# A change to a kernel

A Trainium2 kernel in raw Bass. Each change is traced through the code before it is run; then its result is given, and at the end why.

## The inputs

From the reference program:

~~~python
kernel_name = 'mk_gnn_resnorm_d4_gnn_r32_586bf6'
~~~

The reference program's inputs, by name, type and shape:

~~~text
x: float32 [3125, 128]
src: int32 [53125]
dst: int32 [53125]
edge_attr_128: float32 [53125, 128]
L0_gnn_eps1: float32 []
L0_gnn_w1a: float32 [128, 128]
L0_gnn_b1a: float32 [128]
L0_gnn_g1: float32 [128]
L0_gnn_bt1: float32 [128]
L0_gnn_w1b: float32 [128, 128]
L0_gnn_b1b: float32 [128]
L0_gnn_eps2: float32 []
L0_gnn_w2a: float32 [128, 128]
L0_gnn_b2a: float32 [128]
L0_gnn_g2: float32 [128]
L0_gnn_bt2: float32 [128]
L0_gnn_w2b: float32 [128, 128]
L0_gnn_b2b: float32 [128]
L1_gnn_msg_W1: float32 [384, 128]
L1_gnn_msg_b1: float32 [128]
L1_gnn_msg_W2: float32 [128, 128]
L1_gnn_msg_b2: float32 [128]
L1_gnn_upd_W1: float32 [256, 128]
L1_gnn_upd_b1: float32 [128]
L1_gnn_upd_W2: float32 [128, 128]
L1_gnn_upd_b2: float32 [128]
L1_gnn_ln_gamma: float32 [128]
L1_gnn_ln_beta: float32 [128]
L2_gnn_W1: float32 [3, 256, 256]
L2_gnn_b1: float32 [3, 256]
L2_gnn_gamma: float32 [3, 256]
L2_gnn_beta: float32 [3, 256]
L2_gnn_W2: float32 [3, 128, 256]
L2_gnn_b2: float32 [3, 128]
L3_gnn_W1: float32 [128, 128]
L3_gnn_b1: float32 [128]
L3_gnn_W2: float32 [128, 128]
L3_gnn_b2: float32 [128]
~~~

## The kernel

This version passes the check below. Parts that the changes do not touch are left out, as marked.

~~~python
from contextlib import ExitStack
import numpy as np
import concourse.bass as bass
from concourse import mybir
F32 = mybir.dt.float32
I32 = mybir.dt.int32
BF16 = mybir.dt.bfloat16
FP16 = mybir.dt.float16
FP8 = mybir.dt.float8e4
I8 = mybir.dt.int8
I16 = mybir.dt.int16
ALU = mybir.AluOpType
ACT = mybir.ActivationFunctionType
AX = mybir.AxisListType
D = 128
N_NODES = 3125
N_TILES = -(-N_NODES // D)
NP = N_TILES * D
N_EDGES = 53125
GC = 4
GE = GC * D
NG = -(-N_EDGES // GE)
EP = NG * GE
WIN = 64
N_WIN = NP // WIN
UNROLL = 8
# ... lines 27 to 33 stand in the diff
MAX_COUNT = 15
DENSE_BLOCKS = -(-NP // 512)
SPILLS = 5
LAG = 3
EPS = 1e-5
TINY = 1e-30
BYTES_PER_ONE = 512.0
N_LAYERS2 = 3
WIDE_FROM = WIN
HALVES = (slice(0, N_TILES // 2), slice(N_TILES // 2, N_TILES))
FIRST_ENDS = (512, 1024, 1536, 2048, 2432, 2752, NP)
NODES_PER_GROUP = N_NODES * GE / N_EDGES
FIRST_FROM = [-(-b // NODES_PER_GROUP) + 2 for b in FIRST_ENDS[:-1]] + [NG]
FIRST_FROM = [int(g) for g in FIRST_FROM]
FIRST_SPANS = list(zip((0,) + FIRST_ENDS[:-1], FIRST_ENDS))
N_FIRST = len(FIRST_ENDS)
def first_steps():
    last = N_FIRST - 1
    beside = [[] for _ in range(NG)]
    for b in range(last):
        steps = [(b, p, t) for p in (0, 1, 2, None) for t in range(N_TILES)]
        begin, end = FIRST_FROM[b] + 1, min(FIRST_FROM[b + 1] + 1, NG)
        for n, step in enumerate(steps):
            beside[begin + n * (end - begin) // len(steps)].append(step)
    return beside, [(last, p, t) for p in (None, 0, 1, 2) for t in range(N_TILES)]
WEIGHTS, _at = {}, 0
for _n, _w in ([("w1a", 1), ("w1b", 1), ("w2a", 1), ("w2b", 1), ("msg_xs", 1), ("msg_xd", 1), ("msg_e", 1),
                ("msg_2", 1), ("upd_x", 1), ("upd_a", 1), ("upd_2", 1), ("sage1", 1), ("sage2", 1)]
               + [(f"{k}{l}", w) for l in range(N_LAYERS2) for k, w in
                  (("eh", 2), ("ee", 2), ("eo_lo", 1), ("eo_hi", 1))]):
    WEIGHTS[_n] = (_at, _w * D)
    _at += _w * D
W_COLS = _at
COLS = ["b1a", "g1", "bt1", "b1b", "b2a", "g2", "bt2", "b2b", "upd_b1", "upd_b2", "sage_b1", "sage_b2"] + [
    f"{k}{l}{h}" for l in range(N_LAYERS2) for k in ("b", "g", "bt") for h in (0, 1)] + [f"eo_b{l}" for l in range(N_LAYERS2)]
ROWS = ["msg_b1", "msg_b2", "ln_g", "ln_b"]
PRIMED = {"sc_mm": UNROLL, "sq": UNROLL, "ve_mm": E_SLOTS, "ohT": E_SLOTS, "pre": UNROLL, "sc_add": 2,
          "sq_add": 2, "adj_mm": 2 * KEY_SLOTS, "adj_add": 4, "win_out": 2, "win_t": 2}
ONE_BY_ONE = ["consts", "loaded_sp", "loaded_gam", "loaded_late", "setup_to_pe", "setup_to_dve", "lane_set", "loaded_idx", "windows_set",
              "irregular_set", "act_done", "dve_done", "cleared",
              "e_relu", "idx_lo", "idx_hi", "idx_all", "oh_off", "oh_sq", "msg", "tabd_cast", "tabd_rest", "oh", "oh_x", "mm_x", "add_x", "pre_x", "adj_zero", "key_oh", "lane_sq", "lane_oh",
# ... lines 75 to 85 left out
        self.bank, self.mm, self.free, self.out = bank, mm, free, out
# ... lines 87 to 112 left out
        self.add(oh=NG, sc_mm=NG, sc_add=NG, oh_x=NG * (N_WIN - 1), mm_x=NG * (N_WIN - 1), add_x=NG * (N_WIN - 1))
    def windows(self):
        self.add(win_out=NG + 1, win_t=NG + 1, sc_add=LAG)
# ... lines 116 to 123 left out
def build(nc, x_n, x_t, e_t, src_g, idx_g, dst_p, dst_row, src_p, weights, cols, rows, eps, gammas, out):
    with ExitStack() as ctx:
# ... lines 126 to 157 left out
        adj_at_i = sb("adj_at_i", [1, 2 * NG], I32)
# ... lines 159 to 183 left out
        pairs = region.bitcast(I16)[:, :].rearrange("p (t d) -> p t d", t=N_TILES)
# ... lines 185 to 200 left out
        psum = ctx.enter_context(nc.psum_tensor("psum", [D, 8, 512], F32))
        banks, acc_ps, st_ps, x_ps = psum[:, 0:4, :], psum[:, 4:6, :], psum[:, 6, :], psum[:, 7, :]
# ... lines 203 to 211 left out
        key, lane, weight = (flat_n[:, NP + k * NG * GC:NP + (k + 1) * NG * GC] for k in range(3))
        at_ = NP + 3 * NG * GC
        key_no = flat_n[:, at_:at_ + ADJ_COLS // 2].bitcast(FP16)
        at_ += ADJ_COLS // 2
        lane_ring = flat_n[:, at_:at_ + KEY_SLOTS * GC * D // 2].bitcast(BF16).rearrange(
            "p (s c k) -> p s c k", s=KEY_SLOTS, c=GC)
        at_ += KEY_SLOTS * GC * D // 2
        lane_sq = flat_n[:, at_:at_ + GC * D].rearrange("p (s k) -> p s k", s=1)
        assert at_ + GC * D <= 2 * NP
        KEY_WORDS = GC * ADJ_COLS // 2
        key_ring = [a.bitcast(BF16).rearrange("p (c k) -> p c k", c=GC) for a in
                    [scratch[:, k * KEY_WORDS:(k + 1) * KEY_WORDS] for k in range(KEY_SLOTS - 1)]
                    + [deg[:, 1024:1024 + KEY_WORDS]]]
        check_out = scratch[:, 0:NP // 2].bitcast(BF16)
        over_sum = vec[:, 0:N_TILES]
        parts = [flat_a[:, 3 * NP // 2:2 * NP].bitcast(BF16).rearrange("p (t f) -> p t f", f=D),
                 flat_a[:, NP:3 * NP // 2].bitcast(BF16).rearrange("p (t f) -> p t f", f=D), part2[:, :, :]]
        low_diag = oh_wide.rearrange("p c n -> p (c n)")
        m_ring = [m_half[:, j, :, :] for j in range(UNROLL // 2)] + [
            tN[:, j * GC:(j + 1) * GC, :] for j in range(UNROLL // 2)]
        names = list(PRIMED) + ONE_BY_ONE + [f"{k}{j}" for k, n in RINGS.items() for j in range(n)]
        S = {name: ctx.enter_context(nc.semaphore(name)) for name in names}
        def W(name):
            at, width = WEIGHTS[name]
            return w_all[:, at:at + width]
        def col(name):
            i = COLS.index(name)
            return col_all[:, i:i + 1]
        def row(name):
            i = ROWS.index(name)
            return row_all[:, i * D:(i + 1) * D]
        def blocks():
            return [(a, min(a + 512, NP)) for a in range(0, NP, 512)]
        def quads():
            return [(t0, min(4, N_TILES - t0)) for t0 in range(0, N_TILES, 4)]
        def table_quads(width):
            per = 512 // width
            return [(t0, min(per, N_TILES - t0)) for t0 in range(0, N_TILES, per)]
# ... lines 250 to 255 stand in the diff
        dst_i = scratch[:, 2048:2048 + NG * GC].bitcast(I32)
        a0, a1 = acc[:, 0, :], acc[:, 1, :]
        at_tA = NP // GE
        dst_ring = [(tA[:, j * GE:(j + 1) * GE] if j < at_tA else a1[:, (j - at_tA) * GE:(j - at_tA + 1) * GE]).bitcast(I32)
                    for j in range(E_SLOTS)]
        y3 = tN[:, :, 0:D]
        gmm = scratch[:, 512:512 + 4 * NG]
        def at_diag(k):
            return (diag[0:NG, 0:NG], scratch[0:NG, 3000:3000 + NG], a0[0:NG, 0:NG])[k]
        sq_acc = acc[:, 0, 0:GC * 2 * D]
        sums1 = [(a0, D)]
        sums2 = [(a0, D), (a1, D)]
        node_stats = vec[:, N_TILES:N_TILES + 6 * N_BLOCKS]
        msg_col, msg_v, sum_v = chan[:, 30:31], v_cols[:, 0:1], v_cols[:, 1:2]
        chan_of = [chan[:, 2 * k:2 * k + 2] for k in range(10)]
        SG, AB, B1, MEAN, EX2, VAR, CS, SH, LOW, PER = chan_of
        def chan_cols(l):
            return [col_all[:, COLS.index(f"{k}{l}0"):COLS.index(f"{k}{l}0") + 2] for k in ("g", "bt", "b")]
        def window_ps(slot):
            return banks[:, 2 * slot + 1, 0:2 * WIN]
        sq_ps = acc_ps.rearrange("p b f -> p (b f)")
        def edge_ps(j):
            return banks[:, 2 * (j % 2):2 * (j % 2) + 2, :].rearrange("p b f -> p (b f)")
        def count_first(T):
            T.add(key_oh=NG, lane_oh=NG, lane_sq=NG, adj_mm=2 * NG, adj_add=2 * NG)
            T.banks_empty()
        def count_again(T, first=False):
            if first:
                T.add(block_mm=N_FIRST, block_a=N_FIRST, lane_mm=N_FIRST, deg_sum=N_FIRST)
            else:
                T.add(block_mm=DENSE_BLOCKS, block_a=DENSE_A, block_d=DENSE_BLOCKS - DENSE_A)
            T.add(part_cast=6, part_rest=4, again_done=1, again_ready=1, sc_mm=NG, sc_add=NG, oh=NG, cleared=1, oh_x=NG * (N_WIN - 1), mm_x=NG * (N_WIN - 1),
                  add_x=NG * (N_WIN - 1), table_again=16)
            T.ring("slot_in", 16 * TRIPS)
            T.ring("rows_again", 16 * GC * TRIPS)
            T.banks_empty()
        def count_gin(T):
# ... lines 293 to 321 left out
        def act_idx(act, j, trip):
            half = j // (UNROLL // 2)
            act.copy(idx_ring[:, half, :, :].rearrange("p k c -> p (k c)"),
                     idx_all[:, bass.ds(trip * IDX + half * IDX // 2, IDX // 2)]).then_inc(S["idx_hi" if half else "idx_lo"], 1)
        def pool_gather(pool, j, k, table, at, width, sem):
            for c in range(GC):
                pool.indirect_dma_start(m_ring[j][:, c, at:at + width], None, table[:, :],
                                        bass.IndirectOffsetOnAxis(ap=idx_at(j, k)[:, c:c + 1], axis=0)
                                        ).then_inc(S[f"{sem}{j}"], 16)
        def sp_load_idx(sp, T, g, j):
            sp.wait_ge(S["sc_mm"], T["sc_mm"] + g - (UNROLL - 1))
            sp.nop(nofuse=True)
            sp.dma_start(idx_at(j, 0), src_g[bass.ds(g, 1), :, :].rearrange("a p k -> (a p) k")
                         ).then_inc(S[f"slot_in{j}"], 16)
        def sp_load_e(sp, T, g, j, of=None):
# ... lines 337 to 339 left out
            sp.dma_start(e_ring[:, j % E_SLOTS, :], e_t[:, bass.ds(of * GE, GE)]).then_inc(S[f"slot_in{j % E_SLOTS}"], 16)
        def e_value(T, i, j, loads=1):
            return T[f"slot_in{j % E_SLOTS}"] + 16 * loads * (i * (UNROLL // E_SLOTS) + j // E_SLOTS + 1)
        def dve_window_start(dve, g):
            return dve.value_load(w0_i[0:1, bass.ds(g + LAG, 1)], min_val=0, max_val=N_NODES - 1)
        def dve_one_hot(dve, T, g, j):
            dve.wait_ge(S["sc_mm"], T["sc_mm"] + g - (OH_SLOTS - 1))
            dve.tensor_tensor(oh_ring[:, j % OH_SLOTS, :, :], node_no[:, 0:WIN].unsqueeze(1).to_broadcast([D, GC, WIN]),
                              dst_rel[:, bass.ds(g * GC, GC)].unsqueeze(2).to_broadcast([D, GC, WIN]),
                              ALU.is_equal).then_inc(S["oh"], 1)
# ... lines 350 to 358 left out
        def dve_wide(dve, T, wide, g, sums):
            with dve.If(wide > 0):
                with dve.Fori(1, N_WIN) as k:
                    at = g * (N_WIN - 1) + k
                    dve.scalar_tensor_tensor(out=oh_wide, in0=node_no[:, 0:WIN].unsqueeze(1).to_broadcast([D, GC, WIN]),
                                             scalar=win_off[:, bass.ds(k, 1)],
                                             in1=dst_rel[:, bass.ds(g * GC, GC)].unsqueeze(2).to_broadcast([D, GC, WIN]),
                                             op0=ALU.add, op1=ALU.is_equal).then_inc(S["oh_x"], 1)
                    dve.wait_ge(S["mm_x"], T["mm_x"] + at)
                    for h, (array, m) in enumerate(sums):
                        a = array[0:m, bass.ds(k * WIN, WIN)]
# ... lines 370 to 380 left out
        def dve_segment(dve, T, g, slot, sums):
# ... lines 382 to 384 left out
            for h, (array, m) in enumerate(sums):
                a = array[0:m, bass.ds(w0, WIN)]
                add = dve.tensor_tensor(a, a, acc_ps[0:m, slot, h * WIN:(h + 1) * WIN], ALU.add)
# ... lines 388 to 396 left out
        def act_window(act, T, b, slot, halves):
            act.wait_ge(S["sc_mm"], T["sc_mm"] + b)
            act.wait_ge(S["win_t"], T["win_t"] + b - 1)
            act.copy(win_ring[:, slot, 0:halves * D], acc_ps[:, slot, 0:halves * D]).then_inc(S["win_out"], 1)
        def pe_turn_window(pe, T, b, slot, halves):
# ... lines 402 to 404 left out
            for h in range(halves):
                mm = pe.matmul(window_ps(slot)[:, h * WIN:(h + 1) * WIN], win_ring[:, slot, h * D:(h + 1) * D],
                               fold[:, :], start=True, stop=True)
            mm.then_inc(S["win_t"], 1)
        def dve_window(dve, T, a, w0, slot, halves):
            dve.wait_ge(S["win_t"], T["win_t"] + a - (LAG - 2))
            dve.wait_ge(S["sc_add"], T["sc_add"] + a)
            to = acc[:, 0:halves, bass.ds(w0, WIN)]
            dve.tensor_tensor(to, to, window_ps(slot)[:, 0:halves * WIN].rearrange("p (h n) -> p h n", h=halves), ALU.add
                              ).then_inc(S["sc_add"], 1)
        def dense_out(eng, T):
            for b, (lo, hi) in enumerate(blocks()):
# ... lines 417 to 419 left out
                if b % 2 == 1 and eng is nc.vector:
                    eng.wait_ge(S["block_mm"], T["block_mm"] + b + 1)
                    eng.tensor_scalar(a0[:, lo:hi], psum[:, b, 0:hi - lo], BYTES_PER_ONE, None, ALU.mult).then_inc(S["block_d"], 1)
        def norm_plan(T, tables=False, degrees=False):
# ... lines 424 to 441 left out
        def dve_degrees(dve, T, to, v_col):
            for k, (a, b) in zip(T.turns("d" * N_BLOCKS), blocks()):
                dve.wait_ge(S["turn_mm"], k.mm)
                dve.scalar_tensor_tensor(out=to[:, a:b], in0=deg[:, a:b], scalar=v_col, in1=banks[:, k.bank, 0:b - a],
                                         op0=ALU.mult, op1=ALU.add).then_inc(S["turn_dve"], 1)
# ... lines 447 to 451 left out
        def pe_product(pe, turns, terms, blocks_of=None):
            for n_, (k, (a, b)) in enumerate(zip(turns, blocks())):
# ... lines 454 to 457 left out
                for n, (lhs, rhs) in enumerate(terms):
                    mm = pe.matmul(banks[:, k.bank, 0:b - a], lhs, rhs[:, a:b], start=(n == 0), stop=(n == len(terms) - 1))
                mm.then_inc(S["turn_mm"], 1)
        def act_product(act, turns, to, func, bias):
            for k, (a, b) in zip(turns, blocks()):
                act.wait_ge(S["turn_mm"], k.mm)
                act.activation(to[:, a:b], banks[:, k.bank, 0:b - a], func, bias=bias).then_inc(S["turn_act"], 1)
        def pe_block(pe, k, n, terms):
            a, b = blocks()[n]
            for m, (lhs, rhs) in enumerate(terms):
                mm = pe.matmul(banks[:, k.bank, 0:b - a], lhs, rhs[:, a:b], start=(m == 0), stop=(m == len(terms) - 1))
            mm.then_inc(S["turn_mm"], 1)
        def pe_turn_quad(pe, k, n, tile, by=None):
            t0, tiles = quads()[n]
            for q in range(tiles):
                if by is None:
                    mm = pe.transpose(banks[:, k.bank, q * D:(q + 1) * D], tile(t0 + q), ident[:, :])
                else:
                    mm = pe.matmul(banks[:, k.bank, q * D:(q + 1) * D], tile(t0 + q), by, start=True, stop=True)
            mm.then_inc(S["turn_mm"], 1)
        def pe_rows(pe, k, tiles, rhs, width):
            for q, t in enumerate(tiles):
                mm = pe.matmul(banks[:, k.bank, q * width:(q + 1) * width], xT[:, t * D:(t + 1) * D], rhs, start=True, stop=True)
            mm.then_inc(S["turn_mm"], 1)
        def pe_turn_tiles(pe, turns, tile, product=None):
            for n_, (k, (t0, n)) in enumerate(zip(turns, quads())):
# ... lines 484 to 487 left out
                for q in range(n):
                    mm = pe.transpose(banks[:, k.bank, q * D:(q + 1) * D], tile(t0 + q), ident[:, :])
                mm.then_inc(S["turn_mm"], 1)
        def act_empty(act, turns, to, spans):
            for k, (t0, n) in zip(turns, spans):
                if k.out[0] == "turn_act":
                    act.wait_ge(S["turn_mm"], k.mm)
                    act.copy(*to(k.bank, t0, n)).then_inc(S["turn_act"], 1)
        def dve_empty(dve, turns, to, spans):
            for k, (t0, n) in zip(turns, spans):
                if k.out[0] == "turn_dve":
                    dve.wait_ge(S["turn_mm"], k.mm)
                    dve.tensor_copy(*to(k.bank, t0, n)).then_inc(S["turn_dve"], 1)
        def to_nodes(bank, t0, n):
            return tN[:, t0:t0 + n, 0:D], banks[:, bank, 0:n * D].rearrange("p (t f) -> p t f", f=D)
        def to_table(width, at=0):
            def pair(bank, t0, n):
                return tN[:, t0:t0 + n, at:at + width], banks[:, bank, 0:n * width].rearrange("p (t f) -> p t f", f=width)
            return pair
        def wait_turns(eng, turns):
            for name in ("turn_act", "turn_dve"):
                last = [k.out[1] for k in turns if k.out[0] == name]
                if last:
                    eng.wait_ge(S[name], last[-1])
        def pe_table(pe, turns, src, rhs, width, blocks_of=None):
            for k, (t0, n) in zip(turns, table_quads(width)):
# ... lines 514 to 517 left out
                for q in range(n):
                    mm = pe.matmul(banks[:, k.bank, q * width:(q + 1) * width], src[:, (t0 + q) * D:(t0 + q + 1) * D],
# ... lines 520 to 527 left out
                                 tN[:, stored:t0 + n, at:at + width]).then_inc(S["table_w"], 16)
                    stored = t0 + n
        def pe_program(pe):
            T = Tally()
            pe.wait_ge(S["consts"], 8)
            pe.wait_ge(S["setup_to_pe"], 1)
            for h in range(4):
                mm = pe.transpose(x_ps[0:NG, h * D:(h + 1) * D], gmm[:, h * NG:(h + 1) * NG], ident[:, :])
            mm.then_inc(S["setup_to_dve"], 1)
            pe.wait_ge(S["setup_to_pe"], 2)
            pe.matmul(x_ps[:, 384:386], ones[0:NG, :], small[0:NG, 4:6], start=True, stop=True
                      ).then_inc(S["setup_to_dve"], 1)
            pe.wait_ge(S["setup_to_pe"], 3)
            for k in range(3):
                mm = pe.matmul(x_ps[:, k * D:k * D + NG], ones[0:NG, :], at_diag(k), start=True, stop=True)
            mm.then_inc(S["setup_to_dve"], 1)
            pe.wait_ge(S["windows_set"], 1)
            wide = pe.value_load(any_wide[0:1, 0:1], min_val=0, max_val=NG)
            def first_step(b, p, t):
                lo, hi = FIRST_SPANS[b]
                if p is None:
                    if t == 0 and b:
                        pe.wait_ge(S["deg_sum"], b)
                    mm = pe.matmul(psum[:, 6, 0:hi - lo], ident_h[:, :], adj[:, t, lo:hi], start=(t == 0),
                                   stop=(t == N_TILES - 1))
                    if t == N_TILES - 1:
                        mm.then_inc(S["lane_mm"], 1)
                else:
                    if t == 0:
                        pe.wait_ge(S["part_cast"], 2 * p + 2)
                        if p == 0 and b > 1:
                            pe.wait_ge(S["block_a"], b - 1)
                    mm = pe.matmul(psum[:, 4 + b % 2, 0:hi - lo], parts[p][:, t, :], adj[:, t, lo:hi],
                                   start=(p == 0 and t == 0), stop=(p == 2 and t == N_TILES - 1))
                    if p == 2 and t == N_TILES - 1:
                        mm.then_inc(S["block_mm"], 1)
            for g in range(NG):
                slot = g % KEY_SLOTS
# ... lines 566 to 575 stand in the diff
                    if n == 0 or (p, t) == (0, 0):
                        pe.wait_ge(S["adj_add"], T["adj_add"] + 2 * FIRST_FROM[b])
                    first_step(b, p, t)
            count_first(T)
            def dense(back=False):
                for step in range(3 * N_TILES):
                    p, t = divmod(step, N_TILES)
                    if t in (0, HALVES[1].start):
                        pe.wait_ge(S["part_cast"], T["part_cast"] + 2 * p + (2 if t else 1))
                    if back and p == 0 and t % (N_TILES // SPILLS) == 0:
                        pe.wait_ge(S[f"adj_back{t // (N_TILES // SPILLS)}"], 16)
                    if p == 0 and t == 0:
                        pe.wait_ge(S["adj_add"], T["adj_add"])
                        pe.wait_ge(S["turn_act"], T["turn_act"])
                        pe.wait_ge(S["turn_dve"], T["turn_dve"])
                    for b, (lo, hi) in enumerate(blocks()):
                        mm = pe.matmul(psum[:, b, 0:hi - lo], parts[p][:, t, :], adj[:, t, lo:hi],
                                       start=(p == 0 and t == 0), stop=(p == 2 and t == N_TILES - 1))
                        if p == 2 and t == N_TILES - 1:
                            mm.then_inc(S["block_mm"], 1)
            def gathered(with_degrees):
                pe.wait_ge(S["cleared"], T["cleared"] + 1)
                if with_degrees:
                    pe.matmul(st_ps[:, 0:N_TILES], zero_row[:, :], ones[0:1, 0:N_TILES], start=True, stop=False,
                              skip_group_check=True)
                with pe.Fori(0, TRIPS) as i:
                    for j in range(UNROLL):
                        g = i * UNROLL + j
                        channels = [(lambda c, j=j: m_ring[j][:, c, 0:D], D)]
                        if with_degrees:
                            channels += [(lambda c: ones[:, :], D)]
                            pe.wait_ge(S["src_oh"], g + 1)
                            for c in range(GC):
                                mm = pe.matmul(st_ps[:, 0:N_TILES], lane_ring[:, 0, c, :], lane_ring[:, 1, c, 0:N_TILES],
                                               start=False, stop=(c == GC - 1), skip_group_check=True)
                            mm.then_inc(S["src_mm"], 1)
                        pe.wait_ge(S[f"rows_again{j}"], T[f"rows_again{j}"] + 16 * GC * (i + 1))
                        pe_wide(pe, T, wide, g, channels)
                        pe_segment(pe, T, g, j, channels)
            pe.wait_ge(S["adj_add"], T["adj_add"])
# ... lines 616 to 627 left out
            gather_again = pe.value_load(irregular[0:1, 0:1], min_val=0, max_val=4 * NG + 1)
# ... lines 629 to 722 left out
            def edge1(i, j):
# ... lines 724 to 726 left out
                chunks = [(banks[:, 2 * (j % 2), c * D:(c + 1) * D], slice(c * D, (c + 1) * D)) for c in range(GC)]
# ... lines 728 to 760 left out
            def edge2(l, i, j):
# ... lines 762 to 764 left out
                for c in range(GC):
                    mm = pe.matmul(banks[:, 2 * (j % 2) + c // 2, (c % 2) * 256:(c % 2) * 256 + 256],
# ... lines 767 to 826 left out
        def dve_program(dve):
# ... lines 828 to 832 left out
            v.did(dve.tensor_copy(key_no, scratch[:, 512:512 + ADJ_COLS].bitcast(I32)))
# ... lines 834 to 842 left out
            dve.wait_ge(v.sem, v.did(dve.tensor_scalar(neg, dst_rel[:, :], 0.0, 4.0 * NP, ALU.is_lt, ALU.mult)))
            dve.wait_ge(v.sem, v.did(dve.tensor_tensor(big, neg, dst_rel[:, :], ALU.add)))
            for k in range(2):
                dve.tensor_reduce(gmm[:, k * NG:(k + 1) * NG], big.rearrange("p (g k c) -> p k g c", k=2, c=2)[:, k],
                                  AX.X, ALU.min)
                last = dve.tensor_reduce(gmm[:, (2 + k) * NG:(3 + k) * NG],
                                         dst_rel[:, :].rearrange("p (g k c) -> p k g c", k=2, c=2)[:, k], AX.X, ALU.max)
            last.then_inc(S["setup_to_pe"], 1)
# ... lines 851 to 862 left out
            v.did(dve.tensor_scalar(small[0:NG, 24:26], small[0:NG, 24:26], float(ADJ_WIN), None, ALU.is_ge))
            dve.wait_ge(v.sem, v.did(dve.tensor_scalar(small[0:NG, 4:5], small[0:NG, 3:4], float(WIDE_FROM), None, ALU.is_ge)))
            line, early = small[0:NG, 27:28], small[0:NG, 30:31]
            dve.wait_ge(v.sem, v.did(dve.tensor_scalar(line, line, NODES_PER_GROUP, -2 * NODES_PER_GROUP, ALU.mult, ALU.add)))
# ... lines 867 to 876 left out
            dve.wait_ge(v.sem, v.did(dve.tensor_scalar(small[0:NG, 26:27], x_ps[0:NG, 384:385], 0.0, None, ALU.is_equal)))
            dve.wait_ge(v.sem, v.did(dve.tensor_tensor(small[0:NG, 6:7], small[0:NG, 26:27], small[0:NG, 1:2], ALU.mult)))
            dve.wait_ge(v.sem, v.did(dve.tensor_scalar(ends[:, 0:2], ends[:, 0:2], line, 0.5, ALU.max, ALU.mult)))
            for k, start in enumerate((small[0:NG, 6:7], ends[:, 0:1], ends[:, 1:2])):
                last = dve.tensor_scalar(at_diag(k), ident[0:NG, 0:NG], start, None, ALU.mult)
            last.then_inc(S["setup_to_pe"], 1)
            lane_i, tile_i, odd_i = scratch[:, 0:NG * GC].bitcast(I32), src_i, scratch[:, 512:512 + NG * GC].bitcast(I32)
            tile_f = scratch[:, 1440:1440 + NG * GC]
            dve.wait_ge(v.sem, v.did(dve.tensor_scalar(lane_i, src_i, D - 1, None, ALU.bitwise_and)))
            dve.wait_ge(v.sem, v.did(dve.tensor_copy(lane, lane_i)))
            dve.tensor_scalar(lane, lane, -1.0, None, ALU.mult).then_inc(S["lane_set"], 1)
            v.did(dve.tensor_scalar(odd_i, dst_i, 1, None, ALU.bitwise_and))
            dve.wait_ge(v.sem, v.did(dve.tensor_scalar(tile_i, src_i, D.bit_length() - 1, None, ALU.arith_shift_right)))
            v.did(dve.tensor_copy(weight, odd_i))
            dve.wait_ge(v.sem, v.did(dve.tensor_scalar(dst_i, dst_i, 1, None, ALU.arith_shift_right)))
            v.did(dve.tensor_copy(tile_f, tile_i))
            dve.wait_ge(v.sem, v.did(dve.tensor_copy(key, dst_i)))
            v.did(dve.tensor_scalar(weight, weight, 255.0, 1.0, ALU.mult, ALU.add))
            dve.wait_ge(v.sem, v.did(dve.scalar_tensor_tensor(out=tile_f, in0=tile_f, scalar=float(ADJ_PAIRS), in1=neg,
                                                              op0=ALU.mult, op1=ALU.subtract)))
            dve.wait_ge(v.sem, v.did(dve.tensor_tensor(key, tile_f, key, ALU.add)))
            dve.wait_ge(S["setup_to_dve"], 3)
            v.did(dve.memset(w0_i[:, 0:LAG], 0))
            v.did(dve.tensor_copy(w0_i[:, LAG:LAG + NG], x_ps[0:1, 0:NG]))
            k4 = key.rearrange("p (g k c) -> p k g c", k=2, c=2)
            for k in range(2):
                start = x_ps[:, (k + 1) * D:(k + 1) * D + NG]
                v.did(dve.tensor_copy(adj_at_i[:, :].rearrange("p (g k) -> p k g", k=2)[:, k], start[0:1, :]))
                v.did(dve.tensor_tensor(k4[:, k], k4[:, k], start.unsqueeze(2).to_broadcast([D, NG, 2]), ALU.subtract))
            d3 = dst_rel[:, :].rearrange("p (g k) -> p g k", k=GC)
            dve.wait_ge(v.sem, v.did(dve.tensor_scalar(small[:, 9:10], far, 4.0 * NP, small[:, 10:11], ALU.mult, ALU.add)))
            v.did(dve.tensor_scalar(win_node[:, :], x_ps[:, 0:NG], small[:, 9:10], None, ALU.add))
            v.did(dve.tensor_tensor(d3, d3, x_ps[:, 0:NG].unsqueeze(2).to_broadcast([D, NG, GC]), ALU.subtract))
            dve.wait_ge(S["loaded_sp"], 16 * 3)
            v.did(dve.tensor_scalar(one_eps[:, :], one_eps[:, :], 1.0, None, ALU.add))
            dve.wait_ge(v.sem, v.n)
            dve.memset(small[:, 13:14], 0.0).then_inc(S["windows_set"], 1)
# ... lines 914 to 940 stand in the diff
                    dve.wait_ge(S["part_cast"], T["part_cast"] + 2 * (k - 1) + n + 1)
                    if k == 2:
                        dve.wait_ge(S["part_rest"], T["part_rest"] + n + 1)
# ... lines 944 to 954 stand in the diff
                dve.wait_ge(S["deg_sum"], N_FIRST - 1 + n)
                dve.wait_ge(v.sem, v.did(dve.tensor_scalar(check_out[:, lo:hi], deg_lane[:, lo:hi], MAX_COUNT + 0.25, 0.0,
                                                           ALU.min, ALU.add, accum_out=over_sum[:, n:n + 1])))
            dve.tensor_tensor(small[:, 14:15], over_sum[:, 0:1], over_sum[:, 1:2], ALU.add).then_inc(S["bad_lane"], 1)
            dve.wait_ge(S["bad_mm"], 1)
            complete = small[0:1, 34:35]
            dve.wait_ge(v.sem, v.did(dve.tensor_scalar(complete, x_ps[0:1, 0:1], N_EDGES - 0.1, -1.0, ALU.is_ge, ALU.mult)))
            dve.tensor_tensor(irregular[:, :], complete, small[0:1, 12:13], ALU.add).then_inc(S["irregular_set"], 1)
            dve.wait_ge(S["irregular_set"], 1)
            dve.wait_ge(S["loaded_gam"], 16)
            dve.wait_ge(S["loaded_late"], 16 * 8)
            dve.wait_ge(v.sem, v.did(dve.tensor_scalar(gam_row, gam_row, 0.0, 2.0, ALU.is_ge, ALU.mult)))
            dve.wait_ge(v.sem, v.did(dve.tensor_scalar(gam_row, gam_row, -1.0, None, ALU.add)))
            for l in range(N_LAYERS2):
                for k in ("eh", "ee"):
                    last = dve.tensor_tensor(W(f"{k}{l}"), W(f"{k}{l}"), gam_row[:, l * 2 * D:(l + 1) * 2 * D], ALU.mult)
            v.did(dve.tensor_copy(col("b2b"), x_ps[:, 1:2]))
            v.did(dve.tensor_copy(col("upd_b2"), x_ps[:, 2:3]))
            v.did(dve.tensor_copy(col(f"eo_b{N_LAYERS2 - 1}"), x_ps[:, 3:4]))
            dve.wait_ge(v.sem, v.did(dve.tensor_copy(small[:, 31:32], x_ps[:, D:D + 1])))
            v.did(dve.tensor_scalar(scaled_centre[:, :], centre[:, :], small[:, 31:32], None, ALU.mult))
            last_l = N_LAYERS2 - 1
            centred = [W("w2b"), W("upd_2"), W(f"eo_lo{last_l}"), W(f"eo_hi{last_l}"), row("ln_b")]
            for n, w in enumerate(centred):
                v.did(dve.tensor_reduce(vec[:, n:n + 1], w, AX.X, ALU.add))
            dve.wait_ge(v.sem, v.n)
            means = vec[:, 0:len(centred)]
            dve.wait_ge(v.sem, v.did(dve.tensor_scalar(means, means, -1.0 / D, None, ALU.mult)))
            for n, w in enumerate(centred):
                v.did(dve.tensor_scalar(w, w, vec[:, n:n + 1], None, ALU.add))
            dve.wait_ge(v.sem, v.n)
            dve.memset(small[:, 29:30], 0.0).then_inc(S["signed"], 1)
            gather_again = dve.value_load(irregular[0:1, 0:1], min_val=0, max_val=4 * NG + 1)
            def sources(i, j):
                g = i * UNROLL + j
                at = lane_sq[:, 0, :]
                lane_i, tile_i = at[:, 0:GC].bitcast(I32), at[:, GC:2 * GC].bitcast(I32)
# ... lines 992 to 1000 left out
                dve.tensor_tensor(lane_ring[:, 0, :, :], node_no[:, :].unsqueeze(1).to_broadcast([D, GC, D]),
                                  at[:, 2 * GC:3 * GC].unsqueeze(2).to_broadcast([D, GC, D]), ALU.is_equal)
                dve.tensor_tensor(lane_ring[:, 1, :, 0:N_TILES], node_no[:, 0:N_TILES].unsqueeze(1).to_broadcast([D, GC, N_TILES]),
                                  at[:, 3 * GC:4 * GC].unsqueeze(2).to_broadcast([D, GC, N_TILES]), ALU.is_equal
# ... lines 1005 to 1051 left out
            def gin(layer, inT, g_, bt):
                c = chan
                for a, b in blocks():
                    dve.scalar_tensor_tensor(out=a0[:, a:b], in0=inT[:, a:b], scalar=one_eps[:, layer:layer + 1], in1=a0[:, a:b],
                                             op0=ALU.mult, op1=ALU.add).then_inc(S["gin_in"], 1)
                for n, (k, (a, b)) in enumerate(zip(T.turns("a" * N_BLOCKS), blocks())):
                    dve.wait_ge(S["turn_act"], k.out[1])
                    v.did(dve.bn_stats(out=node_stats[:, 6 * n:6 * n + 6], in_=a1[:, a:min(b, N_NODES)]))
# ... lines 1060 to 1062 left out
                dve.wait_ge(v.sem, v.did(dve.tensor_scalar(c[:, 2:3], c[:, 0:1], -1.0, None, ALU.mult)))
                dve.wait_ge(S["act_done"], layer + 1)
                dve.wait_ge(v.sem, v.did(dve.reciprocal(c[:, 4:5], c[:, 3:4])))
                dve.wait_ge(v.sem, v.did(dve.tensor_tensor(c[:, 5:6], c[:, 4:5], col(g_), ALU.mult)))
                dve.scalar_tensor_tensor(out=c[:, 6:7], in0=c[:, 2:3], scalar=c[:, 5:6], in1=col(bt),
                                         op0=ALU.mult, op1=ALU.add).then_inc(S["gin_coef"], 1)
# ... lines 1069 to 1075 left out
            def again(src3, sources=False):
# ... lines 1077 to 1082 left out
                with dve.Else():
                    if sources:
                        for t in range(N_TILES):
                            dve.wait_ge(S["outdeg_set"], t)
                            dve.tensor_scalar(tN[:, :, D:2 * D], counts[:, t, :].rearrange("p (a b) -> p a b", b=D), 1.0, 0.0,
                                              ALU.mult, ALU.add, accum_out=outdeg[:, t:t + 1]).then_inc(S["outdeg_set"], 1)
# ... lines 1089 to 1096 left out
            def rows_bank(k, tiles):
                return banks[:, k.bank, 0:tiles * D].rearrange("p (t f) -> p t f", f=D)
# ... lines 1099 to 1102 left out
            def norm_blocks(tables=False, degrees=False):
                p = norm_plan(T, tables, degrees)
                for step in range(N_BLOCKS + 7):
                    if degrees and ("out", step) in p:
                        k, (a, b) = p["out", step], blocks()[step]
                        dve.wait_ge(S["turn_mm"], k.mm)
                        dve.scalar_tensor_tensor(out=tA[:, a:b], in0=deg[:, a:b], scalar=sum_v, in1=banks[:, k.bank, 0:b - a],
                                                 op0=ALU.mult, op1=ALU.add).then_inc(S["turn_dve"], 1)
# ... lines 1111 to 1116 left out
                    if 0 <= step - 4 < N_BLOCKS:
# ... lines 1118 to 1121 left out
                        else:
                            dve.wait_ge(v.sem, v.did(dve.reciprocal(inv[:, q], inv[:, q])))
                            dve.tensor_tensor(xN[:, q, :], xN[:, q, :], inv[:, q].unsqueeze(2).to_broadcast([D, tiles, D]),
                                              ALU.mult).then_inc(S["nrm_cent"], 1)
# ... lines 1126 to 1131 left out
            def update_blocks():
                p = update_plan(T)
                for step in range(N_BLOCKS + 8):
                    if ("upd", step) in p:
                        k, (a, b) = p["upd", step], blocks()[step]
                        dve.wait_ge(S["turn_mm"], k.mm)
                        dve.scalar_tensor_tensor(out=tA[:, a:b], in0=banks[:, k.bank, 0:b - a], scalar=col("upd_b2"),
# ... lines 1139 to 1141 left out
                    if ("own", step - 4) in p:
# ... lines 1143 to 1146 left out
                        for i, t in enumerate(range(q.start, q.stop)):
                            own = dve.scalar_tensor_tensor(out=xN[:, t, :], in0=banks[:, k.bank, i * D:(i + 1) * D],
                                                           scalar=inv_own[:, t:t + 1], in1=xN[:, t, :], op0=ALU.mult, op1=ALU.add)
# ... lines 1150 to 1166 left out
            dve.memset(xT[:, N_NODES:NP], 0.0).then_inc(S["xt_ready"], 1)
# ... lines 1168 to 1176 left out
            def one_hot_T(i, j):
# ... lines 1178 to 1180 left out
                dve.tensor_tensor(ohT_ring[:, j % 2, :], dst_ring[j % E_SLOTS],
                                  win_node[:, bass.ds(g, 1)].to_broadcast([D, GE]),
                                  ALU.is_equal).then_inc(S["ohT"], 1)
# ... lines 1184 to 1192 left out
            def add1(i, j):
# ... lines 1194 to 1203 left out
                dve.tensor_tensor(a, a, banks[:, 2 * (j % 2), :].rearrange("p (c f) -> p c f", f=D),
# ... lines 1205 to 1228 left out
            for l in range(N_LAYERS2):
# ... lines 1230 to 1238 left out
                if l == 0:
                    dve.wait_ge(S["nrm_cent"], T["nrm_cent"])
                    v.did(dve.tensor_tensor(xN[:, :, :], xN[:, :, :], inv.unsqueeze(2).to_broadcast([D, N_TILES, D]), ALU.mult))
                dve.wait_ge(v.sem, v.did(dve.tensor_scalar(SG, gam, 0.0, 2.0, ALU.is_ge, ALU.mult)))
                dve.wait_ge(v.sem, v.did(dve.tensor_scalar(SG, SG, -1.0, None, ALU.add)))
                v.did(dve.tensor_tensor(B1, SG, b1, ALU.mult))
                dve.wait_ge(v.sem, v.did(dve.tensor_tensor(AB, SG, gam, ALU.mult)))
                dve.wait_ge(v.sem, v.did(dve.tensor_scalar(AB, AB, TINY, None, ALU.max)))
                dve.wait_ge(v.sem, v.did(dve.reciprocal(PER, AB)))
                dve.wait_ge(v.sem, v.did(dve.tensor_tensor(PER, PER, bet, ALU.mult)))
                dve.wait_ge(v.sem, v.did(dve.tensor_scalar(PER, PER, -1.0, None, ALU.mult)))
# ... lines 1250 to 1274 left out
                dve.wait_ge(v.sem, v.did(dve.tensor_scalar(both, x_ps[:, 0:4], 1.0 / N_EDGES, None, ALU.mult)))
                dve.wait_ge(v.sem, v.did(dve.tensor_tensor(VAR, MEAN, MEAN, ALU.mult)))
# ... lines 1277 to 1281 left out
                dve.wait_ge(v.sem, v.did(dve.tensor_tensor(LOW, CS, PER, ALU.mult)))
                dve.wait_ge(v.sem, v.did(dve.tensor_tensor(LOW, LOW, SH, ALU.subtract)))
                dve.tensor_tensor(low_diag.rearrange("p (h f) -> p h f", h=2), ident[:, :].unsqueeze(1).to_broadcast([D, 2, D]),
                                  LOW.unsqueeze(2).to_broadcast([D, 2, D]), ALU.mult).then_inc(S["spread_diag"], 1)
# ... lines 1286 to 1291 left out
                dve.wait_ge(v.sem, v.did(dve.tensor_tensor(CS, CS, AB, ALU.mult)))
                dve.wait_ge(v.sem, v.did(dve.tensor_tensor(SH, SH, CS, ALU.mult)))
# ... lines 1294 to 1309 left out
                v.did(dve.tensor_scalar(W(f"eo_lo{l}"), W(f"eo_lo{l}"), CS[:, 0:1], None, ALU.mult))
                v.did(dve.tensor_scalar(W(f"eo_hi{l}"), W(f"eo_hi{l}"), CS[:, 1:2], None, ALU.mult))
# ... lines 1312 to 1328 left out
        def act_program(act):
# ... lines 1330 to 1335 left out
            def lane_trips(lo, hi):
                with act.Fori(lo, hi) as i:
                    for j in range(UNROLL):
# ... lines 1339 to 1341 left out
                        for c in range(GC):
                            sq = act.activation(lane_sq[:, 0, c * D:(c + 1) * D], node_no[:, :], ACT.Square,
                                                bias=lane[:, bass.ds(g * GC + c, 1)])
                        sq.then_inc(S["lane_sq"], 1)
                        act.wait_ge(S["adj_mm"], T["adj_mm"] + 2 * (g + 1) - 2 * KEY_SLOTS)
                        act.nop(nofuse=True)
                        act.wait_ge(S["lane_sq"], T["lane_sq"] + g + 1)
                        act.activation(lane_ring[:, j % KEY_SLOTS, :, :].rearrange("p c k -> p (c k)"), lane_sq[:, 0, :],
# ... lines 1350 to 1383 left out
            gather_again = act.value_load(irregular[0:1, 0:1], min_val=0, max_val=4 * NG + 1)
# ... lines 1385 to 1434 left out
            def rows_bank(k, tiles):
                return banks[:, k.bank, 0:tiles * D].rearrange("p (t f) -> p t f", f=D)
            def back(k, n):
                t0, tiles = quads()[n]
                a, b = t0 * D, min((t0 + tiles) * D, N_NODES)
                act.wait_ge(S["turn_mm"], k.mm)
                act.copy(xT[:, a:b], banks[:, k.bank, 0:b - a]).then_inc(S["turn_act"], 1)
# ... lines 1442 to 1445 left out
            def root(to, n, sem, value, then):
                q, _ = quad(n)
                act.wait_ge(S[sem], value)
                act.activation(to[:, q], var[:, q], ACT.Sqrt, bias=eps_c[:, 0:1], scale=1.0 / D).then_inc(S[then], 1)
            def norm_blocks(func, bias, tables=False, degrees=False, cast=False):
                p = norm_plan(T, tables, degrees)
                for step in range(N_BLOCKS + 7):
                    if not degrees and ("out", step) in p:
                        k, (a, b) = p["out", step], blocks()[step]
                        act.wait_ge(S["turn_mm"], k.mm)
                        act.activation(tA[:, a:b], banks[:, k.bank, 0:b - a], func, bias=bias).then_inc(S["turn_act"], 1)
# ... lines 1457 to 1476 left out
            def update_blocks():
                p = update_plan(T)
                for step in range(N_BLOCKS + 8):
# ... lines 1480 to 1492 left out
                    for at, kind in ((0, "row0"), (2, "row1")):
# ... lines 1494 to 1498 left out
                        for i, t in enumerate(range(q.start + at, min(q.start + at + 2, q.stop))):
                            rows = act.activation(tN[:, t, :], banks[:, k.bank, i * 2 * D:(i + 1) * 2 * D], ACT.Identity,
# ... lines 1501 to 1550 left out
            for l in range(N_LAYERS2):
# ... lines 1552 to 1556 left out
                def relu_e(i, j):
# ... lines 1558 to 1560 left out
                    act.activation(e, e, ACT.Relu if l else ACT.Identity,
                                   accum_out=e_sums[:, bass.ds(i * UNROLL + j, 1)]).then_inc(S["e_relu"], 1)
                def keep(i, j, store):
# ... lines 1564 to 1567 left out
                    if store:
                        act.dma_start(pre_dram[bass.ds(g + UNROLL, 1), :, :].rearrange("a p k -> (a p) k"), p
# ... lines 1570 to 1619 left out
        def pool_program(pool):
# ... lines 1621 to 1625 left out
            pool.iota(scratch[:, 512:512 + ADJ_COLS].bitcast(I32), [[1, ADJ_COLS]], base=0, channel_multiplier=0
# ... lines 1627 to 1637 left out
            gather_again = pool.value_load(irregular[0:1, 0:1], min_val=0, max_val=4 * NG + 1)
# ... lines 1639 to 1661 left out
            wide = pool.value_load(any_wide[0:1, 0:1], min_val=0, max_val=NG)
# ... lines 1663 to 1676 left out
            for l in range(N_LAYERS2):
# ... lines 1678 to 1696 left out
                with pool.Fori(0, TRIPS) as i:
                    for j in range(UNROLL):
                        g = i * UNROLL + j
                        pool.wait_ge(S["oh"], T["oh"] + g - 1)
                        pool.tensor_tensor(off_ring[:, j % 2, :].rearrange("p (c n) -> p c n", c=GC),
                                           node_no[:, 0:WIN].unsqueeze(1).to_broadcast([D, GC, WIN]),
                                           dst_rel[:, bass.ds(g * GC, GC)].unsqueeze(2).to_broadcast([D, GC, WIN]),
# ... lines 1704 to 1707 left out
        def sp_program(sp):
            T = Tally()
            for to, of in ((dst_i, dst_p), (src_i, src_p), (xN[:, :, :], x_n.rearrange("(t p) f -> p t f", p=D)),
                           (row_all[:, :], rows.partition_broadcast(D).rearrange("p a f -> p (a f)")),
                           (one_eps[:, :], eps.partition_broadcast(D).rearrange("p a f -> p (a f)"))):
                sp.dma_start(to, of).then_inc(S["loaded_idx" if of in (dst_p, src_p) else "loaded_sp"], 16)
            sp.dma_start(gam_row, gammas.partition_broadcast(D).rearrange("p a f -> p (a f)")).then_inc(S["loaded_gam"], 16)
            for to, of in [(tA[:, :], x_t), (col_all[:, :], cols)] + [
                    (w_all[:, k * W_COLS // 6:(k + 1) * W_COLS // 6], weights[:, k * W_COLS // 6:(k + 1) * W_COLS // 6])
                    for k in range(6)]:
                sp.dma_start(to, of).then_inc(S["loaded_late"], 16)
# ... lines 1719 to 1722 left out
            sp.wait_ge(S["adj_add"], T["adj_add"])
# ... lines 1724 to 1727 left out
            gather_again = sp.value_load(irregular[0:1, 0:1], min_val=0, max_val=4 * NG + 1)
# ... lines 1729 to 1760 left out
            def load1(g, j):
                slot = j % E_SLOTS
# ... lines 1763 to 1765 left out
                sp.dma_start(dst_ring[slot], dst_row[bass.ds(g, 1), :].partition_broadcast(D)
                             .rearrange("p a f -> p (a f)")).then_inc(S[f"slot_in{slot}"], 16)
                w0 = sp.value_load(w0_i[0:1, bass.ds(g + LAG, 1)], min_val=0, max_val=N_NODES - 1)
                for half in (slice(0, WIN), UPPER):
                    sp.dma_start(tabd_ring[half, slot, :], tabd[bass.ds(w0, WIN), :]).then_inc(S[f"slot_in{slot}"], 16)
# ... lines 1771 to 1780 left out
            for l in range(N_LAYERS2):
# ... lines 1782 to 1798 left out
                with sp.Fori(1, TRIPS) as i:
                    for j in range(UNROLL):
# ... lines 1801 to 1803 left out
                        sp.dma_start(m_ring[j].rearrange("p c f -> p (c f)"),
                                     pre_dram[bass.ds(g, 1), :, :].rearrange("a p k -> (a p) k")
# ... lines 1806 to 1819 left out
            stored, full = 0, N_NODES // D
# ... lines 1821 to 1827 left out
            sp.dma_start(out[full * D:N_NODES, :], xN[0:N_NODES - full * D, full, :]).then_inc(S["out_w"], 16)
# ... lines 1829 to 1834 left out
def kernel(**inputs):
# ... lines 1836 to 1847 left out
    both = np.stack([v.reshape(TRIPS, 2, UNROLL // 2, GC, D).transpose(4, 0, 1, 2, 3) for v in (src, dst_ok)], axis=3)
# ... lines 1849 to 1879 left out
    o = nc.dram_tensor("out", (N_NODES, D), F32, kind="ExternalOutput").ap()
    build(nc, *args, o)
    return run_bass_kernel_spmd(nc, [arrays], core_ids=[0]).results[0]["out"]
~~~

## The check

Each version is built for the chip and then run in the instruction-level simulator with its race detector on. The run must end, and the outputs must be finite and agree with the reference within bounds. A version can fail by a data race, a semaphore race, a deadlock, NaN or inf, wrong values, a read of memory that it has not written, or a refusal by the build. The simulator fills memory that was never written with NaN and refuses most reads of bytes that still belong to an earlier tile.

## Change 1, to the kernel above

~~~diff
--- before.py
+++ after.py
@@ -27,7 +27,7 @@
 TRIPS = NG // UNROLL
 E_SLOTS = 8
 OH_SLOTS = 4
-ADJ_WIN = 24
+ADJ_WIN = 20
 ADJ_PAIRS = ADJ_WIN // 2
 ADJ_COLS = ADJ_PAIRS * N_TILES
 KEY_SLOTS = 4
@@ -250,6 +250,9 @@
         N_BLOCKS = len(blocks())
         CAST_BETWEEN = "adadddd"
         DENSE_A = (DENSE_BLOCKS + 1) // 2
+        COUNT_BANKS, COUNT_LAG = 4, 2
+        def count_ps(g, k):
+            return banks[:, g % COUNT_BANKS, k * ADJ_COLS:(k + 1) * ADJ_COLS]
         BESIDE, BEHIND = first_steps()
         ASK_AT, KNOW_AT = N_TILES + 16, N_TILES + 26
         src_i = scratch[:, 1024:1024 + NG * GC].bitcast(I32)
@@ -566,10 +569,11 @@
                 pe.wait_ge(S["key_oh"], T["key_oh"] + g + 1)
                 pe.nop(nofuse=True)
                 pe.wait_ge(S["lane_oh"], T["lane_oh"] + g + 1)
+                if g >= COUNT_BANKS:
+                    pe.wait_ge(S["adj_add"], T["adj_add"] + 2 * (g - COUNT_BANKS + 1))
                 for k in range(2):
-                    pe.wait_ge(S["adj_add"], T["adj_add"] + 2 * g + k - 3)
                     for c in range(2):
-                        mm = pe.matmul(banks[:, 2 * (g % 2) + k, 0:ADJ_COLS], lane_ring[:, slot, 2 * k + c, :],
+                        mm = pe.matmul(count_ps(g, k), lane_ring[:, slot, 2 * k + c, :],
                                        key_ring[slot][:, 2 * k + c, :], start=(c == 0), stop=(c == 1))
                     mm.then_inc(S["adj_mm"], 1)
                 for n, (b, p, t) in enumerate(BESIDE[g]):
@@ -914,27 +918,26 @@
             dve.wait_ge(S["windows_set"], 1)
             wide = dve.value_load(any_wide[0:1, 0:1], min_val=0, max_val=NG)
             sums = [(a0, D), (deg, D)]
-            def add_counts(g, j):
-                for k in range(2):
-                    start = dve.value_load(adj_at_i[0:1, bass.ds(2 * g + k, 1)], min_val=0, max_val=N_NODES // 2)
-                    to = pairs[:, :, bass.ds(start, ADJ_PAIRS)]
-                    dve.wait_ge(S["adj_mm"], T["adj_mm"] + 2 * g + k + 1)
-                    dve.wait_ge(S["adj_add"], T["adj_add"] + 2 * g + k)
-                    dve.tensor_tensor(to, to, banks[:, 2 * (j % 2) + k, 0:ADJ_COLS].rearrange("p (t d) -> p t d", t=N_TILES),
-                                      ALU.add).then_inc(S["adj_add"], 1)
+            def add_half(g, j, k):
+                start = dve.value_load(adj_at_i[0:1, bass.ds(2 * g + k, 1)], min_val=0, max_val=N_NODES // 2)
+                to = pairs[:, :, bass.ds(start, ADJ_PAIRS)]
+                dve.wait_ge(S["adj_mm"], T["adj_mm"] + 2 * g + k + 1)
+                dve.wait_ge(S["adj_add"], T["adj_add"] + 2 * g + k)
+                dve.tensor_tensor(to, to, count_ps(j, k).rearrange("p (t d) -> p t d", t=N_TILES), ALU.add
+                                  ).then_inc(S["adj_add"], 1)
+            def count_group(g, j, lagged=True):
+                dve.wait_ge(S["adj_mm"], T["adj_mm"] + 2 * (g + 1) - 2 * KEY_SLOTS)
+                for c in range(GC):
+                    last = dve.tensor_scalar(key_ring[j % KEY_SLOTS][:, c, :], key_no, key[:, bass.ds(g * GC + c, 1)],
+                                             weight[:, bass.ds(g * GC + c, 1)], ALU.is_equal, ALU.mult)
+                    if c == GC - 1:
+                        last.then_inc(S["key_oh"], 1)
+                    if c % 2 and lagged:
+                        add_half(g - COUNT_LAG, j + UNROLL - COUNT_LAG, c // 2)
             def count_trips(lo, hi):
                 with dve.Fori(lo, hi) as i:
                     for j in range(UNROLL):
-                        g = i * UNROLL + j
-                        dve.wait_ge(S["adj_mm"], T["adj_mm"] + 2 * (g + 1) - 2 * KEY_SLOTS)
-                        for c in range(GC):
-                            last = dve.tensor_scalar(key_ring[j % KEY_SLOTS][:, c, :], key_no,
-                                                     key[:, bass.ds(g * GC + c, 1)], weight[:, bass.ds(g * GC + c, 1)],
-                                                     ALU.is_equal, ALU.mult)
-                        last.then_inc(S["key_oh"], 1)
-                        if j:
-                            add_counts(g - 1, j - 1)
-                    add_counts(g, j)
+                        count_group(i * UNROLL + j, j)
             rest = a0.rearrange("p (t f) -> p t f", f=D)
             def take_rest(k, source):
                 for n, h in enumerate(HALVES):
@@ -944,11 +947,15 @@
                     dve.tensor_tensor(rest[:, h, :], source[:, h, :], parts[k - 1][:, h, :], ALU.subtract
                                       ).then_inc(S["part_rest"], 1)
             dve.wait_ge(S["adj_zero"], len(ZEROS))
-            count_trips(0, 1)
+            for g in range(UNROLL):
+                count_group(g, g, g >= COUNT_LAG)
             take_rest(1, xN)
             count_trips(1, 2)
             take_rest(2, rest)
             count_trips(2, TRIPS)
+            for g in range(NG - COUNT_LAG, NG):
+                for k in range(2):
+                    add_half(g, g, k)
             count_first(T)
             dve.wait_ge(S["adj_mm"], T["adj_mm"])
             for n, (lo, hi) in enumerate(((0, FIRST_ENDS[-2]), (FIRST_ENDS[-2], NP))):
~~~

### Trace

1. The hunks, in order.
 - ADJ_WIN goes from 24 to 20, so ADJ_PAIRS is 10 and ADJ_COLS is 250. This resizes key_no, key_ring and the offsets in flat_n.
 - New COUNT_BANKS=4, COUNT_LAG=2 and `count_ps(g, k)`: bank g%4, columns k*250 to (k+1)*250.
 - PE: both `adj_add` waits per group become one wait for g>=4, and the output moves to count_ps.
 - DVE: add_counts becomes add_half, interleaved with the key one-hots and two groups late.
 - DVE driver: the first trip is unrolled, and a tail adds groups 102 and 103.

2. Sizes. N_TILES=25, NP=3200, NG=104, TRIPS=13. Two halves need 500 fp32 columns, at most 512, so each pair fits in one 2 KiB bank. Banks 0 to 3 lie apart from the first_step banks 4, 5 and 6. KEY_WORDS = 4*250/2 = 500, so key slots are scratch 0:500, 500:1000, 1000:1500 and deg 1024:1524, all within the old 600-word extents taken together. In flat_n, key_no starts at 3200+1248=4448 and takes 125 words. lane_ring is 4573:5597 and lane_sq is 5597:6109, below 6400. Every bitcast starts on a 4-byte word. These places close.

3. Do setup temporaries overlap the new key slots? The source of key_no is scratch 512:762, tile_f is 1440:1856, src_i is 1024:1440. DVE consumes them before `dve.wait_ge(v.sem, v.n)` and `windows_set`, and DVE itself writes the key slots after it. Closed.

4. Does the narrower window lose edges? Each half covers 256 edges, about 15 nodes. The test `is_ge` against `float(ADJ_WIN)` follows the constant. A missing edge also makes `complete` fail against N_EDGES-0.1, which selects the gathering path. The largest start is 1562, and 1562+10 is below 1600. Part of the flag arithmetic is left out, but the printed lines use the constant consistently.

5. Bank index on DVE. In a trip with j=0, `j + UNROLL - COUNT_LAG` is 6, bank 2, and group 8i-2 has residue 2 mod 4. With j=1 it is 7, bank 3, group 8i-1. With j=2 it is 8, bank 0, group 8i. In the unrolled trip g=2 gives 8, bank 0, group 0. In the tail g=102 gives bank 2 and 103 gives bank 3. PE used g%4 each time. Values match.

6. Initial waits. With the unrolled g=0, the DVE waits for T["adj_mm"]+2-8. PRIMED gives adj_mm 2*KEY_SLOTS=8, so if the tally carries the prime the value is 2, not negative; the Tally lines are partly left out. PE has no wait for g<4, and the four banks are fresh at that point: earlier PE output in setup went to x_ps, bank 7.

7. Reuse of a bank. PE at g=4 waits for adj_add T+2*(4-4+1)=T+2, both halves of group 0. At g=50 it waits for T+94, groups 0 to 46. At g=103 it waits for T+200, groups 0 to 99. A write for group g therefore follows every read of group g-4. Closed.

8. Is there a deadlock? PE group g needs key_oh g+1. DVE count_group(g) needs adj_mm of group g-4 and, before c=2, half 0 of group g-2. PE can reach g-2 because its keys were incremented in count_group(g-2), and its bank needs adds through g-6, already issued. BESIDE steps begin at g=FIRST_FROM[b]+1 and wait for 2*FIRST_FROM[b]=2(g-1) adds, meaning groups to g-2. The second half of g-2 is added in count_group(g) itself, after key_oh g+1, and needs only adj_mm of g-2. No cycle. For the last block the wait of 208 adds is met by the tail. take_rest(1) now follows adds only to group 5; ACT lanes to group 7 need adj_mm to group 3, so it still makes progress. The ACT order around the casts is left out.

9. Does the second start flag destroy half 0? The k=1 matmul with start=True clears bits over the whole bank. The Trainium skill's PSUM page states that only bits are cleared and bytes not written keep their data. Half 0 has already had its c=1 matmul, so no accumulation is open there. Values hold.

10. Can PE write and DVE read one bank together? PE does, for k=0, two matmuls to columns 0:250 and `mm.then_inc(S["adj_mm"], 1)`, then immediately k=1 into columns 250:500 of the same bank. Between the halves PE has no wait any longer. DVE for half 0 of group G waits for `T["adj_mm"] + 2 * g + k + 1` = T+2G+1, which is reached after half 0 only.

11. Does an earlier wait close it? Take count_group(10), which adds group 8. Its first wait is adj_mm T+22-8=T+14, groups 0 to 6. The add of (8,0) waits for T+17. Group 8's second half posts T+18. Nothing DVE has waited for covers T+18, so its read of bank 0, columns 0:250, is unordered with PE's write of bank 0, columns 250:500. The lag of two groups is only distance in the DVE program. The tail shows the same: (103,0) waits for T+207 while the write posting T+208 may be in flight. The removed arrangement put half k in bank 2*(g%2)+k, so the two accesses were in different banks.

12. Is actual overlap plausible? PE also waits for lane_oh from ACT, which runs four Square activations of 128 columns and one activation of 512 per group. By the per-instruction costs, about 1.6 to 1.8 us, against roughly 1.3 us of DVE work. DVE can then stand at T+2G+1 and start its add when PE begins half 1. The PSUM page of the Trainium skill states that two engines on one bank and quadrant collide even at disjoint columns, and that the rule is to guard by bank. The output covers all 128 partitions, so every quadrant is shared.

13. Remaining: each adj add waits for the previous adj_add, so overlapping windows of `pairs` stay ordered. `last.then_inc(S["key_oh"], 1)` is on c=3 and follows c=0 to 2 on an in-order engine. key_ring reuse keeps its wait on adj_mm.

14. Weighing. Indices, values, space and progress close. The open place is the half-0 read against the half-1 write in one bank, unordered in all 104 groups. The forecast is a PSUM bank conflict; what remains doubtful is whether the schedule or the detector exposes an access to disjoint columns.

Verdict before the run: it fails with a data race (chance of passing: 36 in 100).

### Result

The version failed with a data race.

~~~text
PsumBankConflict: PSUM bank conflict (core 0): DVE READ(psum) and the earlier PE WRITE(psum) both use PSUM bank 0, partitions 0-31, and nothing orders them: the earlier instruction is PE instruction #12 and engine DVE is only synchronized with PE instructions through #10.
Prior Instruction I-16134 :  PE Matmult out=[dt.float32@psum_set+250:[[4096, 128], [1, 250]]] in=[dt.bfloat16@tN_set+750:[[12800, 128], [1, 250]], dt.bfloat16@tN_set+9530:[[12800, 128], [1, 128]]] start_tensor_calc=False stop_tensor_calc=True tile_size=(128, 128) tile_position=(0, 0)  update:S[adj_mm]++1
Current Instruction I-7757 : DVE TensorTensor out=[dt.int16@region_set:R[DVE_tmp_7760][[40000, 128], [1600, 25], [1, 10]]] in=[dt.int16@region_set:R[DVE_tmp_7760][[40000, 128], [1600, 25], [1, 10]], dt.float32@psum_set:[[4096, 128], [1, 250]]] op=AluOpType.add  update:S[adj_add]++1
~~~

## Trying a fix

Steps 10 and 11 found this fault. The message's PE #12, which writes psum+250 in bank 0, is half 1; DVE is synchronized only through #10, the last matmul of half 0. I-7757 is the half-0 add. Its `+ k + 1` wait must cover both halves, now that `count_ps` pairs them in one bank.

~~~diff
--- before.py
+++ after.py
@@ -922,5 +922,5 @@
                 start = dve.value_load(adj_at_i[0:1, bass.ds(2 * g + k, 1)], min_val=0, max_val=N_NODES // 2)
                 to = pairs[:, :, bass.ds(start, ADJ_PAIRS)]
-                dve.wait_ge(S["adj_mm"], T["adj_mm"] + 2 * g + k + 1)
+                dve.wait_ge(S["adj_mm"], T["adj_mm"] + 2 * g + 2)
                 dve.wait_ge(S["adj_add"], T["adj_add"] + 2 * g + k)
                 dve.tensor_tensor(to, to, count_ps(j, k).rearrange("p (t d) -> p t d", t=N_TILES), ALU.add
~~~

Both adds now wait for the second half's increment, so no PE write to the bank is pending; the next one, for group g+4, already waits for both adds. No cycle arises: PE finishes g-2 with keys through g-2 and adds through g-5, both issued before count_group(g) reaches its first add. Semaphore totals and space are unchanged. The left-out ACT order and the first failure possibly hiding a later fault remain the risks. Chance of passing: 77 in 100.

The patched version passed the check.

The run confirms the repair in the simulator; the patched version was not run on a chip. It cures the fault by ordering the half-0 read after the bank's last matmul. It gives up the overlap of half 0's add with half 1's matmuls of the same group, and keeps the two-group lag and the one-bank pairing. The printed code shows no second place to mend. The forecast's worry about ACT's left-out order and a hidden fault did not come true.

## Why change 1 failed

The rule comes from the Trainium skill's PSUM page: two engines may not use one bank and quadrant together, even at disjoint columns, so a semaphore has to guard the bank and not the columns.

Before the change, the layout `2 * (g % 2) + k` kept the halves of a group in different banks, so waiting for a half's own matmuls was enough.

A chip would be harmed whenever the two overlap: the page gives `PSUM_COLLISION`, status 1004 and wrong data for colliding reads. How often the two-group lag would let them overlap was not measured.

The trace in hindsight. Steps 10 and 11 decided it, and their recounts hold: T+14, T+17 and T+18 for count_group(10), T+207 and T+208 in the tail.

Step 12 rests on timing estimates; the result shows missing order, not that overlap. Step 6 leaves the Tally prime open, and steps 4 and 8 rest partly on left-out lines (the flag arithmetic, ACT's order around the casts). The patched version shares that code, so the simulator met no fault there. The result also settles the doubt in step 14: the checker does object at disjoint columns.

To carry over. When a change packs outputs that had separate PSUM banks into one bank, check that each read on another engine is ordered against every matmul into that bank that shares a quadrant with it, not just against the matmuls that wrote its own columns. Either the read waits for the matmul, or the matmul waits for the read.
